# A change to a kernel

A Trainium2 kernel in raw Bass. Each change is traced through the code before it is run; then its result is given, and at the end why.

## The inputs

From the reference program:

~~~python
kernel_name = 'mk_vit_tower_cls_d2_tok_img1024_r4_a6e81d'
~~~

The reference program's inputs, by name, type and shape:

~~~text
x: float32 [64, 3, 84, 84]
cls_tok: float32 [1, 1, 256]
L0_tok_pixel_masks: float32 [4, 1, 168, 168]
L0_tok_conv_w: float32 [256, 3, 14, 14]
L0_tok_class_emb: float32 [256]
L0_tok_la_ln_q_g: float32 [256]
L0_tok_la_ln_q_b: float32 [256]
L0_tok_la_wq: float32 [256, 256]
L0_tok_la_ln_kv_g: float32 [256]
L0_tok_la_ln_kv_b: float32 [256]
L0_tok_la_wkv: float32 [256, 512]
L0_tok_la_proj_w: float32 [256, 256]
L0_tok_la_proj_b: float32 [256]
L0_tok_ga_ln_q_g: float32 [256]
L0_tok_ga_ln_q_b: float32 [256]
L0_tok_ga_wq: float32 [256, 256]
L0_tok_ga_ln_kv_g: float32 [256]
L0_tok_ga_ln_kv_b: float32 [256]
L0_tok_ga_wkv: float32 [256, 512]
L0_tok_ga_proj_w: float32 [256, 256]
L0_tok_ga_proj_b: float32 [256]
L0_tok_mod_w: float32 [256, 256]
L0_tok_mod_b: float32 [256]
L0_attn_W_in: float32 [512, 256]
L0_attn_b_in: float32 [512]
L0_attn_W_s: float32 [256, 256]
L0_attn_b_s: float32 [256]
L0_attn_W_o: float32 [256, 256]
L0_attn_b_o: float32 [256]
L0_ffn_weight: float32 [256, 256]
L1_attn_basis_w: float32 [64, 256]
L1_attn_core: float32 [64, 64]
L1_attn_head_residual: float32 [16, 64, 64]
L1_attn_v_w: float32 [256, 256]
L1_attn_v_b: float32 [256]
L1_attn_o_w: float32 [256, 256]
L1_attn_o_b: float32 [256]
L1_ffn_gate_w: float32 [8, 256]
L1_ffn_ln_gamma: float32 [256]
L1_ffn_ln_beta: float32 [256]
L1_ffn_fc1s: float32 [8, 1024, 256]
L1_ffn_b1s: float32 [8, 1024]
L1_ffn_fc2s: float32 [8, 256, 1024]
L1_ffn_b2s: float32 [8, 256]
~~~

## The kernel

This version passes the check below. Parts that the changes do not touch are left out, as marked.

~~~python
from contextlib import ExitStack
import numpy as np
import concourse.bass as bass
from concourse import mybir
F32 = mybir.dt.float32
ALU = mybir.AluOpType
ACT = mybir.ActivationFunctionType
AX = mybir.AxisListType
P = 128
C = 256
KC = C // P
IMAGES, PATCH, SIDE, CS = 64, 14, 6, 3
# ... lines 13 to 91 left out
def build(nc, x_d, convw_d, cols_d, cons_d, tokw_d, layw_d, exp_d, b1_d, b2_d, out):
    ctx = ExitStack()
    with ctx:
# ... lines 95 to 98 left out
        bank = [ctx.enter_context(nc.psum_tensor(f"bank{i}", [P, 512], F32)) for i in range(8)]
# ... lines 100 to 246 left out
        S = {}
# ... lines 248 to 343 left out
        def _(pe):
            mm = pe.matmul
            def keep_warm(b, n):
                for _ in range(n):
                    mm(bank[b][:, 0:C], zeros[:, 0:P], zeros[:, :], start=True, stop=True)
# ... lines 349 to 510 left out
            def global_spread(w):
                pe.wait_ge(s("tail_dve"), tail_dve("gattn", w))
                for m in range(KC):
                    i = mm(tail_1[w][:, m * P:(m + 1) * P], heads8[:, m, :],
                           gattn[:, 2, w * P:(w + 1) * P], start=True, stop=True)
                i.then_inc(s("tail_pe"), 1)
# ... lines 517 to 534 left out
            def turn_x(n, g):
                pe.wait_ge(s(f"xn_ready{g}"), TG * (n + 1))
                for u in range(TG):
                    for k in range(KC):
                        i = pe.transpose(bank[4 * g + 1][:, k * GT + u * TR:k * GT + (u + 1) * TR],
                                         xn[0:TR, TG * g + u, k * P:(k + 1) * P], ident[0:TR, 0:TR])
                i.then_inc(s(f"x_turned{g}"), 1)
# ... lines 542 to 560 left out
            def states(g):
                pe.wait_ge(s("val_ready"), KC * (g + 1))
                for m in range(KC):
                    channels(4 * g, m * GT, lw["w_s"], m * P, val[g], "sv_mm")
            def mix(g):
                pe.wait_ge(s("scan_ready"), g + 1)
                tokens(4 * g + 1, scanT[g], lw["w_o"], "mix_done")
            def ternary(g):
                pe.wait_ge(s(f"xT_ready{g}"), 2)
                pe.wait_ge(s("tern_ready"), 1)
                tokens(4 * g + 2, xT[:, g], lw["tern"], "tern_done")
            def latent_and_v(g):
                pe.wait_ge(s(f"xT_ready{g}"), 3)
                channels(4 * g + 3, 0, lw["basis"], 0, xT[:, g], "lat_done")
                for m in range(KC):
                    channels(4 * g + 2, m * GT, lw["v_w"], m * P, xT[:, g], "v_done")
            def head_products(g):
                pe.wait_ge(s("heads_ready"), 4)
                pe.wait_ge(s("lat_ready"), 2 * (g + 1))
                for i in range(NP2):
                    j, p = i // 2 + NP2 // 2 * (i % 2), i % 2
                    rows = slice(p * R, (p + 1) * R)
                    if j == NP2 - 2:
                        pe.wait_ge(s("vT_ready"), 2 * (g + 1))
                    mm(bank[4 * g + (0, 1, 3, 2)[j // 2]][:, (j % 2) * GT:(j % 2 + 1) * GT],
                       heads[rows, 2 * j:2 * j + 2, :], latD[g][rows, :, p, :], start=True, stop=True)\
                        .then_inc(s("lt_done"), 1)
            def att_scores(g):
                pe.wait_ge(s("lt_act"), 2 * (g + 1))
                pe.wait_ge(s("lt_dve"), 2 * (g + 1))
                for im in range(0, GI, 2):
                    i = mm(bank[4 * g][0:AR, im * 2 * T:(im + 2) * 2 * T],
                           ltT[g][:, im * T:(im + 2) * T, :], latD[g][:, im:im + 2, :, :], start=True, stop=True)
                i.then_inc(s("att_scored"), 1)
# ... lines 595 to 604 left out
            def latent_out(g):
                pe.wait_ge(s("y_ready"), (T - 1) * (g + 1))
                tokens(4 * g, yT[g], lw["o_w"], "lat_out_done")
# ... lines 608 to 613 left out
            keep_warm(7, 4)
# ... lines 615 to 644 left out
            turn(8)
            project_keys(0)
            turn(9)
            conv(15)
            turn(10)
            conv(16)
            turn(11)
            scores(0)
            conv(17)
            scores(1)
            turn(12)
            conv(18)
            turn(13)
            scores(2)
            turn_att(0)
            window_means(1)
            turn(14)
            attend(0)
            scores(3)
            means_major(1)
            turn(15)
            turn_att(1)
            turn(16)
            scores(4)
            turn(17)
            means_back(1)
            queries(1)
            turn(18)
            turn_att(2)
            attend(1)
            project_keys(1)
            turn_att(3)
            attend(2)
            turn_att(4)
            attend(3)
            scores(5)
            attend(4)
            scores(6)
            values(0)
            scores(7)
            local_proj(0)
            turn_att(5)
            scores(8)
            local_major(0)
            attend(5)
            scores(9)
            turn_att(6)
            local_back(0)
            turn_att(7)
            attend(6)
            global_scores(0)
            global_values(0)
            attend(7)
            turn_att(8)
            global_spread(0)
            turn_att(9)
            attend(8)
            global_proj(0)
            attend(9)
            pe.wait_ge(s("masked"), 2 * STEPS)
            tokens_major(0)
            pe.wait_ge(s("masked"), 2 * STEPS)
            values(1)
            keep_warm(4, 1)
            local_proj(1)
            turn_x(0, 0)
            local_major(1)
            ternary_mean()
            val_in(0, 0)
            local_back(1)
            val_in(0, 1)
            global_scores(1)
# ... lines 717 to 772 stand in the diff
            keep_warm(3, 1)
            gate_scores(1)
            pe.wait_ge(s("halved"), G)
            for t in range(UT):
                i = pe.transpose(bank[5][:, t * E8:(t + 1) * E8], val8[:, t * P:(t + 1) * P], ident[0:E8, 0:E8])
            i.then_inc(s("vals_turned"), 1)
            keep_warm(3, 14)
            pe.wait_ge(s("top"), 2 * TOP_ROUNDS)
            for t in range(UT):
                i = pe.transpose(bank[4][:, t * E8:(t + 1) * E8], work8[1][:, t * P:(t + 1) * P],
                                 ident[0:E8, 0:E8])
            i.then_inc(s("marks_turned"), 1)
            pe.wait_ge(s("valT_ready"), 1)
            pe.wait_ge(s("top"), 2 * TOP_ROUNDS + 1)
            rank = bank[5][0:P, 0:UT * E8].rearrange("p (t e) -> p t e", e=E8)
            mm(rank, upto[0:P, 0:P], maskT[0:P, 0:UT, :], start=True, stop=False, skip_group_check=True)
            mm(rank[:, 1, :], every[0:P, 0:P], maskT[0:P, 0, :], start=False, stop=False, skip_group_check=True)
            pe.wait_ge(s("top"), 2 * TOP_ROUNDS + UT - 1)
            mm(rank[:, 2:UT, :], every[0:P, 0:P], maskT[0:P, UT:, :], start=False, stop=True,
               skip_group_check=True).then_inc(s("ranked"), 1)
            pe.wait_ge(s("moved"), 16 * MOVES)
            def gather(part):
                for t in range(UT):
                    pe.wait_ge(s("picked"), UT * part + t + 1)
                    for k in range(KC):
                        i = mm(bank[gather_bank[part] + k][:, 0:TOK // 2], xh2u[:, t, k * P:(k + 1) * P],
                               pick[0:P, t, part * HE:(part + 1) * HE, 0:CAP], start=(t == 0), stop=(t == UT - 1))
                i.then_inc(s("gathered"), 1)
            def turn_weights(q):
                if q == 2:
                    pe.wait_ge(s("ysT_dve"), 2)
                    pe.wait_ge(s("ysT_act"), 2)
                for t in range(UT):
                    pe.wait_ge(s("weighted"), UT * (q // 2) + t + 1)
                    i = pe.transpose(bank[4 + q][:, t * P:(t + 1) * P], wpick[0:P, t, 2 * q:2 * q + 2, :],
                                     ident)
                i.then_inc(s("wpick_turned"), 1)
            def hidden(q):
                for side in range(2):
                    e = 2 * q + side
                    if e < 2 * NDESK:
                        pe.wait_ge(s("experts_in"), 16 * 2 * EARLY)
                    else:
                        pe.wait_ge(s("last_w1_in"), 32)
                pe.wait_ge(s("ysT_dve"), q // 2 + 1)
                pe.wait_ge(s("ysT_act"), q // 2 + 1)
                if q >= 1:
                    pe.wait_ge(s("hid_biased"), 2 * q)
                for c in range(2):
                    for k in range(KC):
                        for side in range(2):
                            e = 2 * q + side
                            w1 = expert_half(e, 0).rearrange("p (k f) -> p k f", k=KC)
                            i = mm(bank[c][side * SW:(side + 1) * SW, :], ysT[:, k, e, :],
                                   w1[:, k, c * 512:(c + 1) * 512], start=(k == 0), stop=(k == KC - 1))
                    i.then_inc(s("hid_done"), 1)
            def turn_hidden(q):
                for c in range(2):
                    pe.wait_ge(s("hid_ready"), 2 * q + c + 1)
                    if q >= 1:
                        pe.wait_ge(s("hidT_dve" if c == 0 else "hidT_act"), q)
                    for f in range(4):
                        i = pe.transpose(bank[2 + c][:, f * P:(f + 1) * P],
                                         hid[q % 2][:, (4 * c + f) * P:(4 * c + f + 1) * P], ident)
                    i.then_inc(s("hid_turned"), 1)
            def outputs(q):
                if q >= 1:
                    pe.wait_ge(s("opair_ready"), q)
                if 2 * q >= 2 * NDESK:
                    pe.wait_ge(s("last_w2_in"), 32)
                for f in range(FC):
                    if f == 0:
# ... lines 845 to 876 left out
        def _(dve):
# ... lines 878 to 1026 left out
            def global_mix(w):
                sl = slice(w * P, (w + 1) * P)
                dve.wait_ge(s("tail_pe"), tail_pe("gspread", w))
                dve.wait_ge(s("gvT_ready"), w + 1)
                tt(gprod[:, :, sl], tail_1[w][:, 0:C].rearrange("p (k w) -> p k w", k=KC),
                   gvT[:, :, sl], ALU.mult).then_inc(s("g_chain"), 1)
                dve.wait_ge(s("g_chain"), 4 * w + 4)
                dve.tensor_reduce(gaggT[:, :, w * GI:(w + 1) * GI],
                                  gprod[:, :, sl].rearrange("p k (i w) -> p k i w", w=HW), AX.X, ALU.add)\
                    .then_inc(s("tail_dve"), 1)
            def class_out(w):
                dve.wait_ge(s("tail_pe"), tail_pe("gproj", w))
                for m in range(KC):
                    i = ts(h0T[:, m, w * GI:(w + 1) * GI, T - 1], tail_1[w][:, m * GI:(m + 1) * GI],
                           col("gproj_b", m), col("class_emb", m), ALU.add, ALU.add)
                i.then_inc(s("tail_dve"), 1)
# ... lines 1043 to 1054 left out
            def ternary_weight():
                tmp, tmp2 = tern_tmp
                dve.wait_ge(s("w_chain"), 3)
                ts(tmp, flat, w_scale[:, 2:3], w_scale[:, 0:1], ALU.is_lt, ALU.mult).then_inc(s("w_chain"), 1)
                ts(tmp2, flat, w_scale[:, 1:2], w_scale[:, 0:1], ALU.is_gt, ALU.mult).then_inc(s("w_chain"), 1)
                dve.wait_ge(s("w_chain"), 5)
                tt(flat, tmp2, tmp, ALU.subtract).then_inc(s("tern_ready"), 1)
            def norm_stats(n, g, src=None):
                src = h if src is None else src
                if n == 4:
                    dve.wait_ge(s("shift_ready"), G + g + 1)
                if n == 0:
                    dve.wait_ge(s("h0_ready"), g + 1)
                for u in range(TG):
                    dve.bn_stats(t_st[0:TR, TG * g + u, 0:6], src[0:TR, TG * g + u, :]).then_inc(s(f"t_bn{g}"), 1)
                for u in range(TG):
                    dve.wait_ge(s(f"t_bn{g}"), TG * n + u + 1)
                    dve.bn_aggr(t_mv[0:TR, TG * g + u, :], t_st[0:TR, TG * g + u, :]).then_inc(s(f"t_mv_ready{g}"), 1)
            def norm(n, g, src=None, dst=None):
                src, dst = (h if src is None else src), (xn if dst is None else dst)
                dve.wait_ge(s(f"t_rs_ready{g}"), n + 1)
                if 1 <= n < 4:
                    dve.wait_ge(s(f"x_turned{g}"), n)
                for u in range(TG):
                    t = TG * g + u
                    ts(dst[0:TR, t, :], src[0:TR, t, :], t_mv[0:TR, t, 0:1], t_rs[0:TR, t:t + 1],
                       ALU.subtract, ALU.mult).then_inc(s(f"xn_ready{g}"), 1)
# ... lines 1082 to 1108 left out
            def add_gated(g):
# ... lines 1110 to 1112 left out
                norm_stats(1, g)
            def add_ternary(g):
                add_to_h(g, 4 * g + 2, h, "tern_done", g + 1)
                dve.wait_ge(s(f"h_ready{g}"), 2)
                norm_stats(2, g)
            def latents_out(g):
                dve.wait_ge(s("cleared"), g + 1)
                dve.wait_ge(s("lat_done"), g + 1)
                for p in range(2):
                    dve.tensor_copy(latD[g][p * R:(p + 1) * R, :, p, :],
                                    bank[4 * g + 3][p * R:(p + 1) * R, 0:GT].rearrange("p (i t) -> p i t", t=T))\
                        .then_inc(s("lat_ready"), 1)
            def heads_out(g):
                for n in range(2):
                    dve.wait_ge(s("lt_done"), NP2 * g + (3, 4)[n])
                    b = 4 * g + (0, 3)[n]
                    dve.tensor_copy(ltT[g][:, :, 4 * n:4 * n + 2].rearrange("p n j -> p j n"),
                                    bank[b][:, 0:2 * GT].rearrange("p (j n) -> p j n", j=2)).then_inc(s("lt_dve"), 1)
# ... lines 1131 to 1134 left out
            def att_shift(g):
                dve.wait_ge(s("att_scored"), g + 1)
                flat_a = att[0][g].rearrange("q i b p t -> q i (b p t)")
                tt(flat_a, a4(bank[4 * g][0:AR, 0:2 * GT]),
                   causal.unsqueeze(1).to_broadcast([AR, GI // 2, 4 * T]), ALU.add).then_inc(s("att_chain"), 1)
                dve.wait_ge(s("att_chain"), 3 * g + 1)
                dve.tensor_reduce(st(0, g), a3(0, g), AX.X, ALU.max).then_inc(s("att_chain"), 1)
                dve.wait_ge(s("att_chain"), 3 * g + 2)
                tt(a3(1, g), a3(0, g), bc(st(0, g)), ALU.subtract).then_inc(s("att_chain"), 1)
            def att_norm(g):
                dve.wait_ge(s("att_exp"), g + 1)
                dve.tensor_reduce(st(1, g), a3(1, g), AX.X, ALU.add).then_inc(s("att_sum"), 1)
                dve.wait_ge(s("att_sum"), 3 * g + 1)
                dve.reciprocal(st(2, g), st(1, g)).then_inc(s("att_sum"), 1)
                dve.wait_ge(s("att_sum"), 3 * g + 2)
                tt(a3(0, g), a3(1, g), bc(st(2, g)), ALU.mult).then_inc(s("att_sum"), 1)
            def weigh(g, t):
                y4 = yT[g].rearrange("p k (i t) -> p k i t", t=T)
                v4 = vT[g].rearrange("p k (i t) -> p k i t", t=T)
                dve.wait_ge(s("vT_ready"), KC * (g + 1))
                dve.wait_ge(s("spread_done"), T * g + t + 1)
                i = (T - 1) * g + t - 1
                if t and i >= RING:
                    dve.wait_ge(s("y_ready"), i - RING + 1)
                sp_ = bank[4 * g + 1 + t % 3][:, 0:KC * GT].rearrange("p (k n) -> p k n", k=KC)
                sp_ = sp_[:, :, 0:GI * (t + 1)].rearrange("p k (i u) -> p k i u", u=t + 1)
                tt(product(i, t) if t else y4[:, :, :, 0:1], sp_, v4[:, :, :, 0:t + 1], ALU.mult)\
                    .then_inc(s("y_mul"), 1)
            def product(i, t):
                return prod[i % RING][:, 0:KC * GI * (t + 1)].rearrange("p (k i u) -> p k i u", k=KC, u=t + 1)
            def sum_keys(g, t):
                dve.wait_ge(s("y_mul"), T * g + t + 1)
                dve.tensor_reduce(yT[g].rearrange("p k (i t) -> p k i t", t=T)[:, :, :, t],
                                  product((T - 1) * g + t - 1, t), AX.X, ALU.add).then_inc(s("y_ready"), 1)
            def add_mixed(g):
                dve.wait_ge(s("h_biased"), g + 1)
                add_to_h(g, 4 * g, h, "lat_out_done", g + 1)
                dve.wait_ge(s(f"h_ready{g}"), 3)
                norm_stats(3, g)
# ... lines 1174 to 1177 left out
            def twice_normed(g):
                dve.wait_ge(s(f"xn_ready{g}"), 4 * TG)
                norm_stats(4, g, xn)
# ... lines 1181 to 1256 left out
            aggregate(15)
            stats(16)
            ternary_size()
            norm_tile(14)
            masked(0)
            stats(17)
            aggregate(16)
            norm_tile(15)
            masked(1)
            recip(0)
            norm_tile(16)
            recip(1)
            attT(0)
            stats(18)
            aggregate(17)
            masked(2)
            aggregate(18)
            means_out(1)
            norm_tile(17)
            recip(2)
            ctx0(0)
            means_stats(1)
            masked(3)
            means_norm(1)
            masked(4)
            means_affine(1)
            norm_tile(18)
            attT(1)
            queries_apart(1)
            attT(2)
            recip(3)
            recip(4)
            ctx0(1)
            keys_out(1, 0)
            attT(3)
            ctx0(2)
            keys_out(1, 1)
            ctx0(3)
            attT(4)
            masked(5)
            ctx0(4)
            masked(6)
            recip(5)
            agg_out(0)
            masked(7)
            local_out(0)
            attT(5)
            local_stats(0)
            masked(8)
            ctx0(5)
            recip(6)
            recip(7)
            local_norm(0)
            attT(6)
            recip(8)
            masked(9)
            ctx0(6)
            attT(7)
            global_shift(0)
            recip(9)
            ctx0(7)
            global_norm(0)
            attT(8)
            global_mix(0)
            attT(9)
            ctx0(8)
            class_out(0)
            ctx0(9)
            norm_stats(0, 0)
            agg_out(1)
            norm(0, 0)
            local_out(1)
# ... lines 1329 to 1346 stand in the diff
            add_ternary(0)
# ... lines 1348 to 1391 stand in the diff
            for r in range(TOP_ROUNDS):
                dve.wait_ge(s("top" if r else "halved"), 2 * r if r else G)
                dve.max(m8[:, r, :], src).then_inc(s("top"), 1)
                dve.wait_ge(s("top"), 2 * r + 1)
                dst = work8[r % 2]
                dve.match_replace(dst, m8[:, r, :], src, -1.0).then_inc(s("top"), 1)
                src = dst
            assert src is work8[1]
            marks = lambda b: b[0:P, 0:UT * E8].rearrange("p (t e) -> p t e", e=E8)
            dve.wait_ge(s("marks_turned"), 1)
            ts(maskT[0:P, 0:UT], marks(bank[4]), 0.0, None, ALU.is_lt).then_inc(s("top"), 1)
            for t in range(2, UT):
                dve.wait_ge(s("top"), 2 * TOP_ROUNDS + t - 1)
                tt(maskT[0:P, UT + t - 2, :], maskT[0:P, (0 if t == 2 else UT + t - 3), :], maskT[0:P, t - 1, :],
                   ALU.add).then_inc(s("top"), 1)
            dve.wait_ge(s("ranked"), 1)
            tt(slotT[0:P], marks(bank[5]), maskT[0:P, 0:UT], ALU.mult).then_inc(s("top"), 1)
            dve.wait_ge(s("top"), 2 * TOP_ROUNDS + UT)
            for part in range(2):
                for t in range(UT):
                    e = slice(part * HE, (part + 1) * HE)
                    tt(pick[0:P, t, e, :], slotT[0:P, t, e].unsqueeze(2).to_broadcast([P, HE, SW]),
                       slots[0:P].unsqueeze(1).to_broadcast([P, HE, SW]), ALU.is_equal).then_inc(s("picked"), 1)
            dve.wait_ge(s("cleared"), 3)
            for part in range(2):
                dve.wait_ge(s("gathered"), part + 1)
                ts(ysT[:, 0, part * HE:(part + 1) * HE, 0:CAP],
                   bank[gather_bank[part]][:, 0:TOK // 2].rearrange("p (e c) -> p e c", e=HE), col("ln_g", 0),
                   col("ln_b", 0), ALU.mult, ALU.add).then_inc(s("ysT_dve"), 1)
            def bias(q):
                for c in range(2):
                    dve.wait_ge(s("hid_done"), 2 * q + c + 1)
                    dve.wait_ge(s(f"b1_in{q % 2}"), 32 * (q // 2 + 1))
                    if q >= 2:
                        dve.wait_ge(s("hid_turned"), 2 * (q - 2) + c + 1)
                    tt(hid[q % 2][:, c * 512:(c + 1) * 512], bank[c][:, :], b1_rows[:, q % 2, c * 512:(c + 1) * 512],
                       ALU.add).then_inc(s("hid_biased"), 1)
            def turned(q):
                dve.wait_ge(s("hid_turned"), 2 * q + 1)
                if q >= 2:
                    dve.wait_ge(s("eo_done"), q - 1)
                dve.tensor_copy(hidT[q % 2][:, 0:4, :].rearrange("p f n -> p (f n)"), bank[2][:, :])\
                    .then_inc(s("hidT_dve"), 1)
            def pair(q):
                dve.wait_ge(s("eo_done"), q + 1)
                if q == 0:
                    dve.wait_ge(s("b2_in"), 16 * E8)
                if q >= 2:
                    dve.wait_ge(s("combined"), UT * (q - 1))
                tt(opair[q % 2], bank[4][:, 0:C], b2_rows[:, q, :], ALU.add).then_inc(s("opair_ready"), 1)
            dve.wait_ge(s("weighted"), 2 * UT)
            bias(0)
            for q in range(E8 // 2):
                dve.wait_ge(s("wpick_turned"), q + 1)
                dve.tensor_copy(wpickT[:, q, :], bank[4 + q][:, 0:TOK]).then_inc(s("wpickT_ready"), 1)
            for q in range(E8 // 2):
                if q + 1 < E8 // 2:
                    bias(q + 1)
                turned(q)
                pair(q)
            dve.wait_ge(s("moved"), 2 * 16 * MOVES)
            for t in range(UT):
                dve.wait_ge(s("combined"), UT * (E8 // 2 - 1) + t + 1)
                tt(baseu[:, t, :], bank[5 + t][:, 0:C], baseu[:, t, :], ALU.add).then_inc(s("out_ready"), 1)
        @block.scalar
        def _(act):
            ac = act.activation
            def copy_pe(t):
                act.wait_ge(s("conv_done"), t + 1)
                if t >= RING:
                    act.wait_ge(s("xhat_ready"), t - (RING - 1))
                ac(pe_sb[t % RING][0:TP], conv_bank[t % 2][0:TP, 0:C], ACT.Copy).then_inc(s("pe_copied"), 1)
# ... lines 1464 to 1513 left out
            def xT_out(n, g):
                act.wait_ge(s(f"x_turned{g}"), n + 1)
                ac(xT[:, g].rearrange("p k n -> p (k n)"), bank[4 * g + 1][:, 0:KC * GT], ACT.Copy)\
                    .then_inc(s(f"xT_ready{g}"), 1)
            def gates(g):
                act.wait_ge(s("bhalf_ready"), 1)
                for m in range(KC):
                    act.wait_ge(s("gate_mm"), KC * (g + 1))
                    ac(gate_t[g][:, m, :], bank[4 * g + 2][:, m * GT:(m + 1) * GT], ACT.Tanh,
                       bias=b_in_half[:, m:m + 1], scale=0.5).then_inc(s("gate_tanh"), 1)
# ... lines 1524 to 1528 left out
            def with_norm(i, g):
                act.wait_ge(s("up_ready"), G * i + g + 1)
                act.wait_ge(s("shift_ready"), G * i + g + 1)
                if i:
                    act.wait_ge(s(f"h_ready{g}"), 3)
                for u in range(TG):
                    t = TG * g + u
                    n = ac(base[0:TR, t, :], h[0:TR, t, :], ACT.Identity, bias=t_dn[0:TR, t:t + 1],
                           scale=t_up[0:TR, t:t + 1])
                n.then_inc(s("base_ready"), 1)
            def v_out(g):
                act.wait_ge(s("v_done"), KC * (g + 1))
                for m in range(KC):
                    ac(vT[g][:, m, :], bank[4 * g + 2][:, m * GT:(m + 1) * GT], ACT.Identity, bias=col("v_b", m))\
                        .then_inc(s("vT_ready"), 1)
            def heads_out(g):
                for n in range(2):
                    act.wait_ge(s("lt_done"), NP2 * g + (7, 8)[n])
                    b = 4 * g + (1, 2)[n]
                    ac(ltT[g][:, :, 4 * n + 2:4 * n + 4].rearrange("p n j -> p j n"),
                       bank[b][:, 0:2 * GT].rearrange("p (j n) -> p j n", j=2), ACT.Copy).then_inc(s("lt_act"), 1)
            def att_exp(g):
                act.wait_ge(s("att_chain"), 3 * (g + 1))
                a1 = att[1][g].rearrange("q i b p t -> q (i b p t)")
                ac(a1, a1, ACT.Exp, scale=R ** -0.5).then_inc(s("att_exp"), 1)
            def gate_out(g):
                act.wait_ge(s("gate_done"), g + 1)
                ac(work8[0][:, g * GT:(g + 1) * GT], bank[4 * g + 2][0:E8, 0:GT], ACT.Tanh)\
                    .then_inc(s("gate_tanh2"), 1)
            groups = range(G)
            copy_pe(0)
            copy_pe(1)
            copy_pe(2)
            copy_pe(3)
            affine(0)
            copy_pe(4)
            copy_pe(5)
            affine(1)
            affine(2)
            copy_pe(6)
            affine(3)
            copy_pe(7)
            copy_pe(8)
            affine(4)
            copy_pe(9)
            affine(5)
            copy_pe(10)
            copy_pe(11)
            affine(6)
            copy_pe(12)
            affine(7)
            copy_pe(13)
            affine(8)
            copy_pe(14)
            keys_out(0, 0)
            affine(9)
            keys_out(0, 1)
            affine(10)
            copy_pe(15)
            copy_pe(16)
            affine(11)
            copy_pe(17)
            expo(0)
            affine(12)
            expo(1)
            copy_pe(18)
            affine(13)
            expo(2)
            affine(14)
            ctx1(0)
            affine(15)
            affine(16)
            expo(3)
            affine(17)
            expo(4)
            affine(18)
            ctx1(1)
            keys_out(1, 0)
            ctx1(2)
            keys_out(1, 1)
            ctx1(3)
            ctx1(4)
            expo(5)
            expo(6)
            expo(7)
            mod_out(0)
            ctx1(5)
            expo(8)
            keys_in(0)
            ctx1(6)
            expo(9)
            global_exp(0)
            values_out(0)
            ctx1(7)
            ctx1(8)
# ... lines 1624 to 1640 stand in the diff
            xT_out(1, 1)
# ... lines 1642 to 1654 stand in the diff
            act.wait_ge(s("vals_turned"), 1)
            ac(valT, bank[5][:, 0:UT * E8].rearrange("p (t e) -> p t e", e=E8), ACT.Copy)\
                .then_inc(s("valT_ready"), 1)
            act.wait_ge(s("cleared"), 3)
            for part in range(2):
                act.wait_ge(s("gathered"), part + 1)
                ac(ysT[:, 1, part * HE:(part + 1) * HE, 0:CAP],
                   bank[gather_bank[part] + 1][:, 0:TOK // 2].rearrange("p (e c) -> p e c", e=HE), ACT.Identity,
                   bias=col("ln_b", 1), scale=col("ln_g", 1)).then_inc(s("ysT_act"), 1)
            def gelu(q):
                for c in range(2):
                    act.wait_ge(s("hid_biased"), 2 * q + c + 1)
                    hc = hid[q % 2][:, c * 512:(c + 1) * 512]
                    ac(hc, hc, ACT.Gelu_apprx_tanh).then_inc(s("hid_ready"), 1)
            gelu(0)
            for q in range(E8 // 2):
                if q + 1 < E8 // 2:
                    gelu(q + 1)
                act.wait_ge(s("hid_turned"), 2 * q + 2)
                if q >= 2:
                    act.wait_ge(s("eo_done"), q - 1)
                ac(hidT[q % 2][:, 4:8, :].rearrange("p f n -> p (f n)"), bank[3][:, :], ACT.Copy)\
                    .then_inc(s("hidT_act"), 1)
        @block.gpsimd
        def _(pool):
            pool.memset(zeros[:, :], 0.0).then_inc(s("constants_set"), 1)
            pool.memset(half, -0.5).then_inc(s("constants_set"), 1)
            pool.memset(eps, EPS).then_inc(s("constants_set"), 1)
            pool.wait_ge(s("constants_set"), 3)
            def rsqrt(var, rs, name, parts=P):
                pool.tensor_tensor(rs, var, half[0:parts, 0:rs.shape[1]], ALU.pow).then_inc(s(name), 1)
            def rs_tile(t):
                j = t % RING
                pool.wait_ge(s("mv_ready"), t + 1)
                if t >= RING:
                    pool.wait_ge(s("xhat_ready"), t - (RING - 1))
                pool.tensor_tensor(a_rs[j][0:TP], a_mv[j][0:TP, 1:2], half[0:TP, 0:1], ALU.pow).then_inc(s("rs_ready"), 1)
            def keep_xhat(t):
                j = t % RING
                pool.wait_ge(s("xhat_ready"), t + 1)
                pool.tensor_copy(xhat_all[0:TP, t, :], xhat[j][0:TP]).then_inc(s("xall_done"), 1)
            core = w_of(layw, LAYW, "core")
            coreT = w_of(layw, LAYW, "coreT")
            n_head = 0
            def head_step(i):
                nonlocal n_head
                n_head += 1
                i.then_inc(s("head_steps"), 1)
                pool.wait_ge(s("head_steps"), n_head)
            def prepare_heads(t):
                if t == 3:
                    pool.wait_ge(s("heads_in"), 16)
                    head_step(pool.tensor_tensor(core, core, coreT, ALU.add))
                    head_step(pool.tensor_scalar(core, core, 0.5 / NH, None, ALU.mult))
                if t in (4, 5):
                    a = 4 * (t - 4)
                    head_step(pool.tensor_tensor(tree[:, a:a + 4, :], heads[:, a:a + 4, :], heads[:, a + 8:a + 12, :], ALU.add))
                if t in (6, 7, 8):
                    n = (4, 2, 1)[t - 6]
                    head_step(pool.tensor_tensor(tree[:, 0:n, :], tree[:, 0:n, :], tree[:, n:2 * n, :], ALU.add))
                if t == 8:
                    head_step(pool.tensor_scalar(tree[:, 0, :], tree[:, 0, :], 1.0 / NH, None, ALU.mult))
                    head_step(pool.tensor_tensor(core, core, tree[:, 0, :], ALU.subtract))
                if 9 <= t < 13:
                    four = heads[:, 4 * (t - 9):4 * (t - 8), :]
                    pool.tensor_tensor(four, four, core.unsqueeze(1).to_broadcast([P, 4, R]), ALU.add)\
                        .then_inc(s("heads_ready"), 1)
            def rs_class():
                pool.wait_ge(s("c_norm"), 2)
                rsqrt(c_mv[0:1, 1:2], c_rs[0:1], "c_rs_ready", parts=1)
            def rs_means(w):
                pool.wait_ge(s("win_mv_ready"), w + 1)
# ... lines 1727 to 1745 left out
            def rs_tokens(n, g):
                sl = slice(TG * g, TG * (g + 1))
                pool.wait_ge(s(f"t_mv_ready{g}"), TG * (n + 1))
                rsqrt(t_mv[0:TR, sl, 1], t_rs[0:TR, sl], f"t_rs_ready{g}", parts=TR)
            def rs_and_shift(n, g, i):
                sl = slice(TG * g, TG * (g + 1))
                rs_tokens(n, g)
                if i:
                    pool.wait_ge(s("base_ready"), G)
                pool.tensor_scalar(t_nm[0:TR, sl], t_mv[0:TR, sl, 0], -1.0, None, ALU.mult).then_inc(s("nm_ready"), 1)
                pool.wait_ge(s(f"t_rs_ready{g}"), n + 1)
                pool.wait_ge(s("nm_ready"), G * i + g + 1)
                pool.tensor_scalar(t_up[0:TR, sl], t_rs[0:TR, sl], 1.0, None, ALU.add).then_inc(s("up_ready"), 1)
                pool.tensor_tensor(t_dn[0:TR, sl], t_nm[0:TR, sl], t_rs[0:TR, sl], ALU.mult)\
                    .then_inc(s("shift_ready"), 1)
# ... lines 1761 to 1773 left out
            def bias_h(g):
                v = h[0:TR, TG * g:TG * (g + 1), :]
                pool.wait_ge(s(f"xn_ready{g}"), 3 * TG)
                pool.tensor_tensor(v, v, w_of(layw, LAYW, "ob_row", parts=TR).unsqueeze(1).to_broadcast([TR, TG, C]),
                                   ALU.add).then_inc(s("h_biased"), 1)
            def clear_latents(g):
                pool.wait_ge(s(f"h_ready{g}"), 1)
                pool.memset(latD[g], 0.0).then_inc(s("cleared"), 1)
            groups = range(G)
            rs_class()
            rs_tile(0)
            rs_tile(1)
            rs_tile(2)
            keep_xhat(0)
            keep_xhat(1)
            keep_xhat(2)
            rs_tile(3)
            rs_tile(4)
            rs_tile(5)
            keep_xhat(3)
            keep_xhat(4)
            keep_xhat(5)
            prepare_heads(3)
            rs_tile(6)
            rs_tile(7)
            keep_xhat(6)
            prepare_heads(4)
            rs_means(0)
            keep_xhat(7)
            prepare_heads(5)
            rs_tile(8)
            rs_tile(9)
            keep_xhat(8)
            prepare_heads(6)
            rs_tile(10)
            keep_xhat(9)
            prepare_heads(7)
            rs_tile(11)
            rs_tile(12)
            keep_xhat(10)
            prepare_heads(8)
            keep_xhat(11)
            prepare_heads(9)
            rs_tile(13)
            keep_xhat(12)
            prepare_heads(10)
            keep_xhat(13)
            prepare_heads(11)
            rs_tile(14)
            rs_tile(15)
            keep_xhat(14)
            prepare_heads(12)
            rs_tile(16)
            keep_xhat(15)
            probs(0)
            keep_xhat(16)
            probs(1)
            rs_tile(17)
            rs_tile(18)
            keep_xhat(17)
            probs(2)
            rs_means(1)
            keep_xhat(18)
            probs(3)
            probs(4)
            probs(5)
            rs_local(0)
            class_tokens()
            probs(6)
            probs(7)
            probs(8)
            probs(9)
# ... lines 1846 to 1865 stand in the diff
            pool.wait_ge(s("valT_ready"), 1)
            pool.wait_ge(s("picked"), 2 * UT)
            for part in range(2):
                for t in range(UT):
                    e = slice(part * HE, (part + 1) * HE)
                    pool.tensor_tensor(wpick[:, t, e, :], pick[:, t, e, :],
                                       valT[:, t, e].unsqueeze(2).to_broadcast([P, HE, SW]), ALU.mult)\
                        .then_inc(s("weighted"), 1)
def chunked(w):
    w = np.asarray(w)
    return w.reshape(KC, P, -1).transpose(1, 0, 2).reshape(P, -1)
def packed(table, total, parts):
    out = np.zeros((P, total), np.float32)
    for name, a in parts.items():
        at, n = table[name]
        out[:a.shape[0], at:at + n] = a.reshape(a.shape[0], n)
    return out
def twice(w):
    return np.concatenate([w, w], 0)
def constants():
    rows = np.arange(H8 * WT)[:, None] // H8
    mask = np.where(np.arange(TP)[None] // NWIN == rows, 0.0, NEG)
    rows = CUT_A + np.arange(H8 * (WT - CUT_A))[:, None] // H8
    mask_cut = np.where(np.arange(TP)[None] // NWIN == rows, 0.0, NEG)
    at = np.arange(AR)
    im, jt = at // (NP2 * T), at % (NP2 * T)
    late = np.arange(T)[None, None, None] > (jt // NP2)[:, None, None, None]
    other = np.arange(2)[None, :, None, None] != im[:, None, None, None]
    causal = np.where(late | other, NEG, np.zeros((1, 1, 2, 1)))
    chan = np.arange(P)
    spread = (jt[:, None, None, None] == np.arange(T)[None, None, :, None] * NP2 + chan[None, None, None] // HD) \
        & (im[:, None, None, None] == np.arange(2)[None, :, None, None])
    heads8 = np.arange(H8)[:, None, None] == (np.arange(KC)[:, None] * P + chan[None])[None] // DH
    headcol = (np.arange(KC)[None, :, None] * P + chan[:, None, None]) // DH == np.arange(H8)[None, None]
    f = lambda a: np.asarray(a, np.float32)
    return packed(CONS, CONS_N, {
        "ident": f(np.eye(P)),
        "mask": f(mask), "mask_cut": f(mask_cut), "causal": f(causal),
        "slots": f(np.tile(np.arange(1, SW + 1), (P, 1))), "spread": f(spread), "heads8": f(heads8),
        "headcol": f(headcol), "mean": f(np.full((P, P), 1.0 / (C * C))), "upto": f(np.triu(np.ones((P, P)))),
        "all": f(np.ones((P, P)))})
def kernel(**inputs):
    import concourse.bacc as _bacc
    from concourse.bass_utils import run_bass_kernel_spmd as _run
    g = {k: np.asarray(v) for k, v in inputs.items()}
    x = g["x"].reshape(IMAGES, 3, 2, CS, PATCH, 2, CS, PATCH)
    x = x.transpose(1, 4, 7, 0, 2, 5, 3, 6).reshape(PIX, WINDOWS * NWIN)
    full = np.zeros((KX * KP, TILES * TP), np.float32)
    full[:PIX, :WINDOWS * NWIN] = x
    xs = np.zeros((TILES, P, KX, TP), np.float32)
    xs[:, :KP] = full.reshape(KX, KP, TILES, TP).transpose(2, 1, 0, 3)
    cw = np.zeros((KX * KP, C), np.float32)
    cw[:PIX] = g["L0_tok_conv_w"].reshape(C, PIX).T
    cw = np.pad(cw.reshape(KX, KP, C).transpose(1, 0, 2).reshape(KP, KX * C), ((0, P - KP), (0, 0)))
    t = lambda n: g["L0_tok_" + n]
    tokw = packed(TOKW, TOKW_N, {
        "wq": chunked(t("la_wq")), "wkT": chunked(t("la_wkv")[:, :C].T), "wv": chunked(t("la_wkv")[:, C:]),
        "proj": chunked(t("la_proj_w")), "mod": chunked(t("mod_w")), "gwq": chunked(t("ga_wq")),
        "gwkT": chunked(t("ga_wkv")[:, :C].T), "gwv": chunked(t("ga_wkv")[:, C:]),
        "gproj": chunked(t("ga_proj_w"))})
    perm = np.arange(C).reshape(NP2, 2, HD).transpose(1, 0, 2).reshape(-1)
    basis = g["L1_attn_basis_w"].T
    layw = packed(LAYW, LAYW_N, {
        "w_in": chunked(g["L0_attn_W_in"].T), "w_s": chunked(g["L0_attn_W_s"].T),
        "w_o": chunked(g["L0_attn_W_o"].T), "tern": chunked(g["L0_ffn_weight"].T),
        "basis": chunked(np.concatenate([basis, basis], 1)), "v_w": chunked(g["L1_attn_v_w"].T[:, perm]),
        "o_w": chunked(g["L1_attn_o_w"].T[perm]), "gate": chunked(g["L1_ffn_gate_w"].T),
        "heads": twice(g["L1_attn_head_residual"].transpose(1, 0, 2)), "core": twice(g["L1_attn_core"]),
        "coreT": twice(g["L1_attn_core"].T), "bo_row": np.tile(g["L0_attn_b_o"], (P, 1)),
        "ob_row": np.tile(g["L1_attn_o_b"], (P, 1))})
    cols = packed(COLS, COLS_N, {
        "q_g": chunked(t("la_ln_q_g")), "q_b": chunked(t("la_ln_q_b")), "kv_g": chunked(t("la_ln_kv_g")),
# ... lines 1938 to 1956 left out
~~~

## The check

Each version is built for the chip and then run in the instruction-level simulator with its race detector on. The run must end, and the outputs must be finite and agree with the reference within bounds. A version can fail by a data race, a semaphore race, a deadlock, NaN or inf, wrong values, a read of memory that it has not written, or a refusal by the build. The simulator fills memory that was never written with NaN and refuses most reads of bytes that still belong to an earlier tile. The race detector takes semaphore waits and drains, with what follows from them, as order. Queue order serves between TensorE's matmuls and transposes, except in the row-tile case below; on another engine it does not order a compute instruction's write after an earlier compute instruction's read, whatever the distance. It also counts as data races, when nothing orders them, two engines on one PSUM bank and 32-partition quadrant, reads included; two matmuls from different row tiles of one tiling mode into one bank and quadrant; and two Pool instructions in which different Q7 cores both read or both write the same 16 partitions, the cores being counted from each operand's start partition. A wait on an engine's compute instruction covers its earlier compute instructions. Most reads of SBUF or PSUM bytes last written under another tensor's name are refused, padding included.

## Change 1, to the kernel above

~~~diff
--- before.py
+++ after.py
@@ -717,56 +717,61 @@
             global_values(1)
             gate_in(0, 0)
             gate_in(0, 1)
-            states(0)
             keep_warm(4, 1)
             global_spread(1)
-            mix(0)
+            states(0)
             global_proj(1)
             keep_warm(4, 1)
             tokens_major(1)
             pe.wait_ge(s("val_ready"), KC)
-            keep_warm(3, 4)
-            turn_x(1, 0)
+            mix(0)
+            keep_warm(3, 2)
             turn_x(0, 1)
             keep_warm(3, 1)
             val_in(1, 0)
             val_in(1, 1)
+            turn_x(1, 0)
             gate_in(1, 0)
             gate_in(1, 1)
             states(1)
             ternary(0)
+            keep_warm(3, 1)
             mix(1)
             pe.wait_ge(s("val_ready"), KC * G)
-            keep_warm(3, 2)
+            keep_warm(3, 5)
             turn_x(2, 0)
+            keep_warm(3, 1)
             turn_x(1, 1)
+            keep_warm(3, 1)
+            ternary(1)
             latent_and_v(0)
-            ternary(1)
+            keep_warm(7, 1)
             head_products(0)
-            keep_warm(7, 2)
             turn_x(2, 1)
+            keep_warm(7, 1)
+            latent_and_v(1)
             att_scores(0)
-            latent_and_v(1)
             head_products(1)
-            keep_warm(3, 1)
+            att_scores(1)
             spread_att(0, 0)
             spread_att(0, 1)
             spread_att(0, 2)
-            att_scores(1)
             spread_att(0, 3)
             spread_att(0, 4)
             spread_att(0, 5)
-            latent_out(0)
-            keep_warm(3, 2)
             spread_att(1, 0)
             spread_att(1, 1)
             spread_att(1, 2)
+            latent_out(0)
+            keep_warm(3, 2)
             spread_att(1, 3)
             spread_att(1, 4)
             spread_att(1, 5)
+            keep_warm(3, 2)
             turn_x(3, 0)
+            keep_warm(3, 2)
             gate_scores(0)
-            keep_warm(3, 3)
+            keep_warm(3, 2)
             latent_out(1)
             keep_warm(3, 7)
             turn_x(3, 1)
@@ -1329,18 +1334,18 @@
             local_stats(1)
             ternary_scale()
             local_norm(1)
+            ternary_weight()
             val_out(0)
-            ternary_weight()
             global_shift(1)
             global_norm(1)
+            global_mix(1)
             gates_out(0)
+            class_out(1)
             scan(0)
-            global_mix(1)
-            class_out(1)
+            norm_stats(0, 1)
+            norm(0, 1)
             add_gated(0)
-            norm_stats(0, 1)
             norm(1, 0)
-            norm(0, 1)
             val_out(1)
             gates_out(1)
             scan(1)
@@ -1348,44 +1353,44 @@
             add_gated(1)
             norm(2, 0)
             norm(1, 1)
+            add_ternary(1)
             latents_out(0)
-            add_ternary(1)
+            norm(2, 1)
             heads_out(0)
-            norm(2, 1)
+            latents_out(1)
             att_shift(0)
-            latents_out(1)
+            heads_out(1)
             att_norm(0)
+            att_shift(1)
             weigh(0, 0)
             weigh(0, 1)
             sum_keys(0, 1)
-            heads_out(1)
             weigh(0, 2)
             weigh(0, 3)
+            att_norm(1)
             sum_keys(0, 2)
             sum_keys(0, 3)
-            att_shift(1)
             weigh(0, 4)
             weigh(0, 5)
-            att_norm(1)
             sum_keys(0, 4)
             sum_keys(0, 5)
             weigh(1, 0)
             weigh(1, 1)
-            add_mixed(0)
-            norm(3, 0)
             weigh(1, 2)
-            weigh(1, 3)
             sum_keys(1, 1)
             sum_keys(1, 2)
+            weigh(1, 3)
+            weigh(1, 4)
             sum_keys(1, 3)
-            weigh(1, 4)
             weigh(1, 5)
             sum_keys(1, 4)
             sum_keys(1, 5)
+            add_mixed(0)
+            norm(3, 0)
+            add_mixed(1)
             twice_normed(0)
+            norm(3, 1)
             halve(0)
-            add_mixed(1)
-            norm(3, 1)
             twice_normed(1)
             halve(1)
             src = val8
@@ -1624,17 +1629,17 @@
             ctx1(9)
             tokens_out(0)
             xT_out(0, 0)
+            with_norm(0, 0)
             mod_out(1)
             keys_in(1)
-            gates(0)
             global_exp(1)
             values_out(1)
+            gates(0)
             states_out(0)
-            with_norm(0, 0)
             tokens_out(1)
-            xT_out(1, 0)
             xT_out(0, 1)
             with_norm(0, 1)
+            xT_out(1, 0)
             gates(1)
             states_out(1)
             xT_out(2, 0)
@@ -1642,13 +1647,13 @@
             v_out(0)
             heads_out(0)
             xT_out(2, 1)
+            v_out(1)
             att_exp(0)
-            v_out(1)
             heads_out(1)
             att_exp(1)
             xT_out(3, 0)
+            gate_out(0)
             with_norm(1, 0)
-            gate_out(0)
             xT_out(3, 1)
             gate_out(1)
             with_norm(1, 1)
@@ -1846,20 +1851,20 @@
             rs_and_shift(0, 0, 0)
             rs_local(1)
             bias_base(0)
+            rs_and_shift(0, 1, 0)
+            rs_tokens(1, 0)
             clear_latents(0)
-            rs_tokens(1, 0)
-            rs_and_shift(0, 1, 0)
             bias_base(1)
             rs_tokens(2, 0)
             rs_tokens(1, 1)
-            bias_h(0)
             clear_latents(1)
             rs_tokens(2, 1)
+            bias_h(0)
             bias_h(1)
             rs_and_shift(3, 0, 1)
+            rs_and_shift(3, 1, 1)
             rs_tokens(4, 0)
             norm_again(0)
-            rs_and_shift(3, 1, 1)
             rs_tokens(4, 1)
             norm_again(1)
             pool.memset(ysT, 0.0).then_inc(s("cleared"), 1)
~~~

### Trace

1. Hunks in order.
- PE: `states(0)` (bank 0) and `mix(0)` (bank 1) go later. `turn_x(1,0)` (bank 1) follows `val_in(1,*)`. `ternary(1)` (bank 6) precedes `latent_and_v(0)` (banks 3, 2). `latent_and_v(1)` precedes `att_scores(0)`. `att_scores(1)` precedes all spreads. `latent_out(0)` follows `spread_att(1,2)`. `keep_warm` on banks 3 and 7 changes place and count.
- DVE, first: `ternary_weight`, `global_mix(1)`, `class_out(1)`, `norm_stats(0,1)` and `norm(0,1)` go earlier.
- DVE, second: group 1 attention goes earlier, `add_mixed(0)` goes after `sum_keys(1,5)`, and `add_mixed(1)` precedes `twice_normed(0)`.
- ACT: `with_norm(0,0)`, `gates(0)`, `xT_out(1,0)`, `v_out(1)` and `gate_out(0)` move.
- Pool: `rs_and_shift(0,1,0)`, `bias_h(0)`, `clear_latents(0)` and `rs_and_shift(3,1,1)` move.

2. Early deadlock? `with_norm(0,0)` needs `up_ready` and `shift_ready` 1, from Pool's first call. `bias_base(0)` then leads to `rs_and_shift(0,1,0)`, which needs group 1 stats. On DVE these follow `class_out(1)`, `scan(0)`. `class_out(1)` needs `global_proj(1)`, behind `states(0)`, whose `val_ready` comes from the earlier `val_out(0)`. `tokens_major(1)` precedes PE's wait in `mix(0)`, so the `h0_ready` chain does not need `mix(0)`. `norm(0,1)` needs no x_turned. `add_gated(0)` follows, with `mix(0)` already issued. No cycle here.

3. Middle: PE runs `turn_x(0,1)`, `val_in(1,*)`, `turn_x(1,0)`, gates, `states(1)`, `ternary(0)`, `mix(1)`. ACT matches: `xT_out(0,1)`, `xT_out(1,0)`, `gates(1)`. DVE's `add_ternary(0)` and `add_gated(1)` find their matmuls ahead of `turn_x(2,0)`. Then `ternary(1)` feeds `add_ternary(1)` before `latents_out(0)`. Both orders agree.

4. Does `ternary(1)` collide with `gates(1)` in bank 6? It waits `xT_ready1` ≥ 2; `xT_out(1,1)` is behind `gates(1)` on ACT, and a wait covers earlier instructions. For bank 2, `xT_out(1,0)` is still behind `gates(0)`. Closed.

5. Can `keep_warm` hit a bank being read? The Trainium skill's PSUM page makes any two engines on one bank and quadrant an error. `keep_warm(3,2)` follows `wait val_ready KC`; bank 3 is next filled by `latent_and_v(0)`. The `val_in` bank is left out, but the preceding wait covers `val_out(0)`. Both `keep_warm(7,1)` follow `val_ready KC*G` and precede `latent_and_v(1)`, the next bank 7 writer. After `latent_out(0)`, bank 3 was last read by `weigh(0,5)` (1+5%3=3). That call waits `y_ready` 5, the increment of `sum_keys(0,5)`, which waits y_mul 6. Safe.

6. Attention: `heads_out(1)` waits lt_done 11, 12 (DVE) and 15, 16 (ACT); DVE reaches it after `att_shift(0)`, whose `att_scored` 1 precedes `head_products(1)`. `v_out(1)` precedes `att_exp(0)`, so vT_ready 4 is available. `att_norm(0)` precedes `att_shift(1)`; `att_scores(1)` needs lt counts 4, both reachable. att_chain goes 3 then 6, att_sum 3 then 6, group order kept.

7. Ring: `weigh(1,4)` has i=8 and waits y_ready 9-RING; seven sums precede it. `weigh(1,2)`, i=6, waits 7-RING with five. `weigh(1,5)`, i=9, waits 10-RING with eight. RING=2 suffices; the old `weigh(1,3)`, i=7 after five sums, needed RING at least 3. The spreads keep their order (spread_done 1..12). `spread_att` bodies are left out. PE's `spread_att(1,0)` needs att_norm(1), ahead of `weigh(0,4)` on DVE; `spread_att(0,5)` is already issued.

8. Tail: `latent_out(1)` is behind `turn_x(3,0)` and `gate_scores(0)`; DVE runs `norm(3,0)` before `add_mixed(1)`, and ACT runs `xT_out(3,0)`. `halve(0)` lines are left out; `gate_out(0)` is earlier now, so its tanh is not behind `with_norm(1,0)`. shift_ready stays 1,2,3,4.

9. WAR on shared stats? The second `t_mv` write for group 0 waits shift_ready 3; `rs_tokens(4,0)` waits `t_mv_ready0` 5·TG, which covers `norm(3,0)`. `add_ternary(1)` rewrites h after tern_done 2, which follows `turn_x(1,1)` and hence `norm(1,1)`. `xT_out(1,0)` overwrites xT after `turn_x(1,0)`, queued behind `gate_in(0,*)`. Ordered.

10. Riskiest moved access: `keep_warm(3,2)` behind `latent_out(0)`, closed by `pe.wait_ge(s("y_ready"), (T - 1) * (g + 1))`. No fault shows in the printed lines; the remaining risk lies in the left-out helpers (`tail_1` banks, `halve`, `norm_again`). The forecast is a pass.

Verdict before the run: it passes the check (chance of passing: 86 in 100).

### Result

The version passed the check.

## Why change 1 passed

A near version failed with a data race:

~~~text
PsumBankConflict: PSUM bank conflict (core 0): DVE READ(bank7) and the earlier PE WRITE(bank7) both use PSUM bank 7, partitions 0-31, and nothing orders them: the earlier instruction is PE instruction #525 and engine DVE is only synchronized with PE instructions through #519.
Prior Instruction I-927 :  PE Matmult out=[dt.float32@bank7_set:[[512, 128], [1, 256]]] in=[dt.float32@zeros_set:[[256, 128], [1, 256]], dt.float32@zeros_set:[[256, 128], [1, 128]]] start_tensor_calc=True stop_tensor_calc=True tile_size=(128, 128) tile_position=(0, 0) 
[cut]
~~~

From that version to this one (the hunks that bear on the fault; 7 others are left out):

~~~diff
--- before.py
+++ after.py
@@ -744,10 +747,10 @@
             latent_and_v(0)
             keep_warm(7, 1)
+            head_products(0)
             turn_x(2, 1)
-            head_products(0)
+            keep_warm(7, 1)
             latent_and_v(1)
             att_scores(0)
             head_products(1)
-            keep_warm(7, 2)
             att_scores(1)
             spread_att(0, 0)
~~~

The easiest place to break was where the bank 7 warm-up matmuls stand. `keep_warm` increments and waits on nothing, so only its place in the PE queue protects it.

In this version both `keep_warm(7, 1)` calls follow `pe.wait_ge(s("val_ready"), KC * G)` and precede `latent_and_v(1)`, which fills bank 7 next. DVE's `latents_out(1)` waits for `lat_done` 2, an increment queued after them.

The near version had `keep_warm(7, 2)` between `head_products(1)` and `att_scores(1)`. There `heads_out(1)` reads bank 4·1+3 = 7 after waiting only for `lt_done` 8+4 = 12, the fourth product of group 1. The other four products and the warm-ups come later in the queue, so DVE's wait does not cover them. That fits "synchronized with PE instructions through #519" against PE #525, a matmul from `zeros`. The message names only DVE and bank 7, so `heads_out(1)` is the likely reader; `latents_out(1)` is excluded, since `head_products(1)` waits for its `lat_ready`.

The deciding rule is the check's, and the PSUM page agrees: two engines on one bank and quadrant need an order, reads included.

On a chip. No chip run of this version is shown, and a pass in the simulator leaves that open.

The trace in hindsight. The forecast was right. Step 5 decided it: it placed both bank 7 warm-ups after the `val_ready` wait and before `latent_and_v(1)`, the very order that the near version broke.

Step 9 is false at "The second t_mv write for group 0 waits shift_ready 3". That wait stands under `if n == 4`, the fifth round of `t_mv` writes for group 0 (n = 0 to 4). The rounds between were not traced.

The counts in steps 6 and 7 hold on recount: `lt_done` 11, 12, 15, 16; i = 8 with seven sums ahead; RING at least 3 for the old order.

Steps 5, 7 and 8 rest partly on left-out lines (`val_in`, `spread_att`, `halve`), and step 5 gives no closing line for `keep_warm(4, 1)` in bank 4. The pass settles these for the simulator only.

To carry over. When dummy matmuls that signal nothing are moved, find the next reader of their PSUM bank on another engine and check that its wait is on a matmul queued after them, and that earlier readers are covered by a PE wait before them.
